# Whole macaron block (ternary FFN, eight linear-attention layers, ternary FFN) as one hand-synchronised five-engine kernel

A Trainium2 kernel in raw Bass, reviewed for correctness before it was run.

## The reference

~~~python
import numpy as np
import jax
import jax.numpy as jnp
def _softmax(x, axis=-1):
    return jax.nn.softmax(x, axis=axis)
def _gelu(x):
    return jax.nn.gelu(x, approximate=True)
def _silu(x):
    return jax.nn.silu(x)
def _sigmoid(x):
    return jax.nn.sigmoid(x)
def _layernorm(x, axis=-1, eps=1e-05):
    m = jnp.mean(x, axis=axis, keepdims=True)
    v = jnp.var(x, axis=axis, keepdims=True)
    return (x - m) / jnp.sqrt(v + eps)
def _scatter_add(tgt, idx, src, axis=0):
    return tgt.at[idx].add(src)
def _segment_sum(src, seg, n):
    return jax.ops.segment_sum(src, seg, n)
kernel_name = 'mk_macaron_d1_jaxref_r8_087d8a'
def setup_inputs(seed: int=0):
    np.random.seed(seed)
    _w = jnp.asarray
    def _L0_attn_setup():
        import jax, jax.numpy as jnp
        import numpy as np
        NUM_BLOCKS = 8
        D = 128
        FF = 512
        B, S = (4, 512)
        EPS_ATTN = 1e-06
        EPS_LN = 1e-06
        def _ln(x, scale, bias):
            m = jnp.mean(x, axis=-1, keepdims=True)
            v = jnp.var(x, axis=-1, keepdims=True)
            return (x - m) * jax.lax.rsqrt(v + EPS_LN) * scale + bias
        def _forward(x, Wq, bq, Wk, bk, Wv, bv, Wo, bo, ln1_s, ln1_b, W1, b1, W2, b2, ln2_s, ln2_b):
            gelu = lambda t: jax.nn.gelu(t, approximate=True)
            fmap = lambda t: jax.nn.elu(t) + 1.0
            for i in range(NUM_BLOCKS):
                residual = x
                Q = fmap(x @ Wq[i] + bq[i])
                K = fmap(x @ Wk[i] + bk[i])
                value = x @ Wv[i] + bv[i]
                KV = jnp.einsum('nsh,nsh->nh', K, value)
                Ksum = jnp.sum(K, axis=1)
                Z = 1.0 / (Q * Ksum[:, None, :] + EPS_ATTN)
                V = Q * KV[:, None, :] * Z
                attn_out = gelu(V @ Wo[i] + bo[i])
                x = _ln(attn_out + residual, ln1_s[i], ln1_b[i])
                residual = x
                h = gelu(x @ W1[i] + b1[i])
                ff_out = gelu(h @ W2[i] + b2[i])
                x = _ln(ff_out + residual, ln2_s[i], ln2_b[i])
            return x
        key = jax.random.key(seed)
        ks = jax.random.split(key, 16)
        g = lambda k, shape, fan: jax.random.normal(k, shape, jnp.float32) * (1.0 / np.sqrt(fan))
        inp = {'x': jax.random.normal(ks[0], (B, S, D), jnp.float32), 'Wq': g(ks[1], (NUM_BLOCKS, D, D), D), 'bq': jnp.zeros((NUM_BLOCKS, D), jnp.float32), 'Wk': g(ks[2], (NUM_BLOCKS, D, D), D), 'bk': jnp.zeros((NUM_BLOCKS, D), jnp.float32), 'Wv': g(ks[3], (NUM_BLOCKS, D, D), D), 'bv': jnp.zeros((NUM_BLOCKS, D), jnp.float32), 'Wo': g(ks[4], (NUM_BLOCKS, D, D), D), 'bo': jnp.zeros((NUM_BLOCKS, D), jnp.float32), 'ln1_s': jnp.ones((NUM_BLOCKS, D), jnp.float32), 'ln1_b': jnp.zeros((NUM_BLOCKS, D), jnp.float32), 'W1': g(ks[5], (NUM_BLOCKS, D, FF), D), 'b1': jnp.zeros((NUM_BLOCKS, FF), jnp.float32), 'W2': g(ks[6], (NUM_BLOCKS, FF, D), FF), 'b2': jnp.zeros((NUM_BLOCKS, D), jnp.float32), 'ln2_s': jnp.ones((NUM_BLOCKS, D), jnp.float32), 'ln2_b': jnp.zeros((NUM_BLOCKS, D), jnp.float32)}
        return inp
    _L0_attn_in = _L0_attn_setup()
    def _L0_ffn_setup():
        import jax, jax.numpy as jnp
        import numpy as np
        EPS = 1e-08
        def _ternary_linear(x, w):
            alpha = jnp.mean(jnp.abs(w))
            w_t = jnp.sign(w) * (jnp.abs(w) > 0.5 * alpha).astype(w.dtype)
            w_q = w + jax.lax.stop_gradient(w_t - w)
            d = x.shape[-1]
            rms = jnp.sqrt(jnp.sum(x * x, axis=-1, keepdims=True)) / jnp.sqrt(jnp.asarray(d, x.dtype))
            x_norm = x / (rms + EPS)
            return jnp.einsum('bsd,fd->bsf', x_norm, w_q)
        key = jax.random.key(seed)
        k1, k2, k3 = jax.random.split(key, 3)
        d_model, d_ff = (128, 512)
        B, S = (4, 512)
        x = jax.random.normal(k1, (B, S, d_model), dtype=jnp.float32)
        w_up = jax.random.normal(k2, (d_ff, d_model), dtype=jnp.float32) * 0.02
        w_down = jax.random.normal(k3, (d_model, d_ff), dtype=jnp.float32) * 0.02
        return {'x': x, 'w_up': w_up, 'w_down': w_down}
    _L0_ffn_in = _L0_ffn_setup()
    _d = {'L0_attn_x': _L0_attn_in['x'], 'L0_attn_Wq': _L0_attn_in['Wq'], 'L0_attn_bq': _L0_attn_in['bq'], 'L0_attn_Wk': _L0_attn_in['Wk'], 'L0_attn_bk': _L0_attn_in['bk'], 'L0_attn_Wv': _L0_attn_in['Wv'], 'L0_attn_bv': _L0_attn_in['bv'], 'L0_attn_Wo': _L0_attn_in['Wo'], 'L0_attn_bo': _L0_attn_in['bo'], 'L0_attn_ln1_s': _L0_attn_in['ln1_s'], 'L0_attn_ln1_b': _L0_attn_in['ln1_b'], 'L0_attn_W1': _L0_attn_in['W1'], 'L0_attn_b1': _L0_attn_in['b1'], 'L0_attn_W2': _L0_attn_in['W2'], 'L0_attn_b2': _L0_attn_in['b2'], 'L0_attn_ln2_s': _L0_attn_in['ln2_s'], 'L0_attn_ln2_b': _L0_attn_in['ln2_b'], 'L0_ffn_w_up': _L0_ffn_in['w_up'], 'L0_ffn_w_down': _L0_ffn_in['w_down']}
    _x0 = _d['L0_attn_x']
    _d['L0_attn_x'] = jax.random.normal(jax.random.fold_in(jax.random.key(seed), 1), (16, 256, 128), dtype=_x0.dtype)
    del _x0
    return _d
def reference(L0_attn_x, L0_attn_Wq, L0_attn_bq, L0_attn_Wk, L0_attn_bk, L0_attn_Wv, L0_attn_bv, L0_attn_Wo, L0_attn_bo, L0_attn_ln1_s, L0_attn_ln1_b, L0_attn_W1, L0_attn_b1, L0_attn_W2, L0_attn_b2, L0_attn_ln2_s, L0_attn_ln2_b, L0_ffn_w_up, L0_ffn_w_down):
    def _L0_attn_ref(x, Wq, bq, Wk, bk, Wv, bv, Wo, bo, ln1_s, ln1_b, W1, b1, W2, b2, ln2_s, ln2_b):
        import jax, jax.numpy as jnp
        import numpy as np
        NUM_BLOCKS = 8
        D = 128
        FF = 512
        B, S = (4, 512)
        EPS_ATTN = 1e-06
        EPS_LN = 1e-06
        def _ln(x, scale, bias):
            m = jnp.mean(x, axis=-1, keepdims=True)
            v = jnp.var(x, axis=-1, keepdims=True)
            return (x - m) * jax.lax.rsqrt(v + EPS_LN) * scale + bias
        def _forward(x, Wq, bq, Wk, bk, Wv, bv, Wo, bo, ln1_s, ln1_b, W1, b1, W2, b2, ln2_s, ln2_b):
            gelu = lambda t: jax.nn.gelu(t, approximate=True)
            fmap = lambda t: jax.nn.elu(t) + 1.0
            for i in range(NUM_BLOCKS):
                residual = x
                Q = fmap(x @ Wq[i] + bq[i])
                K = fmap(x @ Wk[i] + bk[i])
                value = x @ Wv[i] + bv[i]
                KV = jnp.einsum('nsh,nsh->nh', K, value)
                Ksum = jnp.sum(K, axis=1)
                Z = 1.0 / (Q * Ksum[:, None, :] + EPS_ATTN)
                V = Q * KV[:, None, :] * Z
                attn_out = gelu(V @ Wo[i] + bo[i])
                x = _ln(attn_out + residual, ln1_s[i], ln1_b[i])
                residual = x
                h = gelu(x @ W1[i] + b1[i])
                ff_out = gelu(h @ W2[i] + b2[i])
                x = _ln(ff_out + residual, ln2_s[i], ln2_b[i])
            return x
        return _forward(x, Wq, bq, Wk, bk, Wv, bv, Wo, bo, ln1_s, ln1_b, W1, b1, W2, b2, ln2_s, ln2_b)
    def _L0_ffn_ref(x, w_up, w_down):
        import jax, jax.numpy as jnp
        import numpy as np
        EPS = 1e-08
        def _ternary_linear(x, w):
            alpha = jnp.mean(jnp.abs(w))
            w_t = jnp.sign(w) * (jnp.abs(w) > 0.5 * alpha).astype(w.dtype)
            w_q = w + jax.lax.stop_gradient(w_t - w)
            d = x.shape[-1]
            rms = jnp.sqrt(jnp.sum(x * x, axis=-1, keepdims=True)) / jnp.sqrt(jnp.asarray(d, x.dtype))
            x_norm = x / (rms + EPS)
            return jnp.einsum('bsd,fd->bsf', x_norm, w_q)
        h = jax.nn.gelu(_ternary_linear(x, w_up), approximate=False)
        return _ternary_linear(h, w_down)
    x = L0_attn_x
    x = x + 0.5 * _L0_ffn_ref(_layernorm(x, axis=-1), L0_ffn_w_up, L0_ffn_w_down)
    x = x + _L0_attn_ref(_layernorm(x, axis=-1), L0_attn_Wq, L0_attn_bq, L0_attn_Wk, L0_attn_bk, L0_attn_Wv, L0_attn_bv, L0_attn_Wo, L0_attn_bo, L0_attn_ln1_s, L0_attn_ln1_b, L0_attn_W1, L0_attn_b1, L0_attn_W2, L0_attn_b2, L0_attn_ln2_s, L0_attn_ln2_b)
    x = x + 0.5 * _L0_ffn_ref(_layernorm(x, axis=-1), L0_ffn_w_up, L0_ffn_w_down)
    return x
_drawn_inputs = setup_inputs
def setup_inputs(seed=0):
    import zlib
    import numpy as np
    out = dict(_drawn_inputs(seed))
    spreads = {'L0_attn_bq': (0.0, 2.0),
     'L0_attn_bk': (0.0, 2.0),
     'L0_attn_bv': (0.0, 0.44),
     'L0_attn_bo': (0.0, 0.389),
     'L0_attn_ln1_s': (1.0, 0.2),
     'L0_attn_ln1_b': (0.0, 0.317),
     'L0_attn_b1': (0.0, 0.8),
     'L0_attn_b2': (0.0, 0.362),
     'L0_attn_ln2_s': (1.0, 0.2),
     'L0_attn_ln2_b': (0.0, 0.409)}
    factors = {'L0_attn_Wq': 29.368, 'L0_attn_Wk': 24.198}
    for name, (base, spread) in spreads.items():
        noise = np.random.default_rng([zlib.crc32(name.encode()), seed]).standard_normal(out[name].shape)
        drawn = base * np.exp(spread * noise) if base else spread * noise
        out[name] = jnp.asarray(drawn.astype(out[name].dtype))
    for name, factor in factors.items():
        out[name] = (out[name] * factor).astype(out[name].dtype)
    return out
~~~

## The kernel

A first version; none has passed the check yet.

The kernel keeps all 4096 tokens in SBUF as eight tiles of 512 and runs both ternary feed-forward halves and the eight attention layers without a round trip to DRAM. Layers 1 to 7 run in a loop on each engine. Each layer is cut into four ticks that hold tiles at four stages, so PE, ACT, DVE and Pool overlap. Q/K/V and W1 products are split into high and low float32r parts to keep near-fp32 accuracy. Counting semaphores order every hand-over, and the next layer's weights are split and staged while the current layer runs.

~~~python
from contextlib import ExitStack
from types import SimpleNamespace
import concourse.bass as bass
from concourse import mybir
P = 128
LAYERS = 8
SEQ = 256
TILE = 2 * SEQ
NT = 8
BLK = TILE // P
FC = 4
FF = FC * P
TICKS = NT // 2
EPS_ATTN = 1e-6
EPS_LN = 1e-6
EPS_OUTER = 1e-5
EPS_RMS = 1e-8
F32 = mybir.dt.float32
F32R = mybir.dt.float32r
ALU = mybir.AluOpType
ACT = mybir.ActivationFunctionType
AX_X = mybir.AxisListType.X
BQ, BK, BV, BO, LN1S, LN1B, B2, LN2S, LN2B, B1 = (LAYERS * k for k in range(10))
NPAR = B1 + FC * LAYERS
DMA = 16
class Tile:
    def __init__(self, lay, rel):
        self.n = lay * NT + (rel + 1)
        self.layer = lay + rel // NT
        self.slot = rel % NT
        self.par = rel % 2
        self.chunks = lay * (NT * FC) + rel * FC
        self.first = rel % NT == 0
def tick_tiles(lay, tick):
    def tiles(*rels):
        if isinstance(lay, int):
            rels = [r for r in rels if 0 <= lay * NT + r < LAYERS * NT]
        return [Tile(lay, r) for r in rels]
    a = 2 * tick
    return tiles(a, a + 1), tiles(a - 2, a - 1), tiles(a - 4, a - 3), tiles(a - 5)
def at_least(eng, sem, value):
    if not isinstance(value, int) or value > 0:
        eng.wait_ge(sem, value)
def wait_apart(eng, s, sem, value):
    if not isinstance(value, int):
        value = eng.to_reg(value)
        eng.wait_ge(s.consts, 1)
    eng.wait_ge(sem, value)
def column(m, base, layer, k=0, per=1):
    if isinstance(layer, int):
        c = base + layer * per + k
        return m.par[:, c:c + 1]
    return m.par[:, bass.ds(layer * per + (base + k), 1)]
def macaron(nc, x_in, Wq, bq, Wk, bk, Wv, bv, Wo, bo, ln1_s, ln1_b, W1, b1, W2, b2, ln2_s, ln2_b,
            w_up, w_down, ident_in, out):
    x_rows = x_in.rearrange("b s d -> (b s) d").rearrange("(t j p) d -> t p j d", j=BLK, p=P)
    out_rows = out.rearrange("b s d -> (b s) d").rearrange("(t j p) d -> t p j d", j=BLK, p=P)
    W2_rows = W2.rearrange("l (c p) d -> l p c d", p=P)
    with ExitStack() as ctx:
        m, s = SimpleNamespace(), SimpleNamespace()
        def sb(name, shape, dt=F32):
            return ctx.enter_context(nc.sbuf_tensor(name, [P] + shape, dt))
        def sem(name):
            return ctx.enter_context(nc.semaphore(name))
        bank = [ctx.enter_context(nc.psum_tensor(f"bank{i}", [P, TILE], F32)) for i in range(8)]
        m.ps_q, m.ps_k, m.ps_v, m.ps_o, m.ps_h0, m.ps_h1, m.ps_ty, m.ps_tz = bank
        m.ps_h = (m.ps_h0, m.ps_h1)
        m.ident = sb("ident", [P])
        m.ones = sb("ones", [P])
        m.eps = sb("eps", [1])
        m.minus_half = sb("minus_half", [BLK])
        m.plus_half = sb("plus_half", [BLK])
        m.x_tm = sb("x_tm", [NT, BLK, P])
        m.x_fm = sb("x_fm", [NT, TILE])
        m.x_hi = sb("x_hi", [NT, TILE], F32R)
        m.x_lo = sb("x_lo", [NT, TILE], F32R)
        m.par_rows = sb("par_rows", [P])
        m.par = sb("par", [NPAR])
        m.upT = sb("upT", [FC, P], F32R)
        m.downT = sb("downT", [FC, P])
        m.wqkv = [sb(f"wqkv_{x}", [3, P], F32R) for x in ("hi", "lo")]
        m.w1 = [sb(f"w1_{x}", [FC, P], F32R) for x in ("hi", "lo")]
        m.wo = sb("wo", [P])
        m.w2 = sb("w2", [FC, P])
        m.next_qkv = [sb(f"next_qkv_{x}", [3, P], F32R) for x in ("hi", "lo")]
        m.next_w1 = [sb(f"next_w1_{x}", [FC, P], F32R) for x in ("hi", "lo")]
        m.raw_qkv = sb("raw_qkv", [3, P])
        m.raw_w1 = sb("raw_w1", [FC, P])
        m.e_k = sb("e_k", [2, TILE])
        m.e_q = sb("e_q", [2, TILE])
        m.elu_k = sb("elu_k", [2, TILE])
        m.elu_q = sb("elu_q", [2, TILE])
        m.kf = sb("kf", [2, TILE])
        m.kvf = sb("kvf", [2, TILE])
        m.ksum = sb("ksum", [2, 2])
        m.kvacc = sb("kvacc", [2, 2])
        m.kv = sb("kv", [2, 2])
        m.den = sb("den", [2, TILE])
        m.num = sb("num", [2, TILE])
        m.rec = sb("rec", [2, TILE])
        m.nwt = sb("nwt", [2, TILE])
        m.vf = sb("vf", [2, TILE])
        m.y = [sb(f"y{i}", [2, TILE]) for i in (1, 2)]
        m.z = [sb(f"z{i}", [2, BLK, P]) for i in (1, 2)]
        m.st = [sb(f"st{i}", [2, BLK, 6]) for i in (1, 2)]
        m.mv = [sb(f"mv{i}", [2, BLK, 2]) for i in (1, 2)]
        m.ve = [sb(f"ve{i}", [2, BLK]) for i in (1, 2)]
        m.rstd = [sb(f"rstd{i}", [2, BLK]) for i in (1, 2)]
        m.h = sb("h", [2, FC, TILE])
        for name in (
            "setup_loaded consts abs_sums abs_total thresholds above ternary ternary_turned "
            "par_turned setup_kept "
            "raw_qkv_loaded raw_w1_loaded wqkv_loaded wo_loaded w1_loaded w2_loaded "
            "raw_qkv_hi raw_w1_hi next_qkv_split next_w1_split "
            "proj_k proj_q proj_v proj_o ff_up ff_down turned_y1 turned_z1 turned_y2 turned_z2 "
            "exp_k exp_q ksum log_den recip gelu_o gelu_h gelu_ff x1_full x_full "
            "neg_k neg_q expm1_k expm1_q elu_k elu_q kv_acc kv_ready newton_a newton_c v_ready "
            "stats1 mv1 z1 x1_hi stats2 mv2 z2 x_hi "
            "den_ready num_ready y1 y2 ve1 ve2 rstd1 rstd2 x1_split x_split"
        ).split():
            s.__dict__[name] = sem(name)
        f = [ffn_buffers(sb, sem, m, tag) for tag in ("in", "out")]
        d = SimpleNamespace(
            x_rows=x_rows, out_rows=out_rows, ident=ident_in, w_up=w_up, w_down=w_down,
            qkv=(Wq, Wk, Wv), Wo=Wo, W1=W1, W2=W2_rows, b1=b1,
            vectors=((BQ, bq), (BK, bk), (BV, bv), (BO, bo), (LN1S, ln1_s), (LN1B, ln1_b), (B2, b2),
                     (LN2S, ln2_s), (LN2B, ln2_b)))
        block = ctx.enter_context(nc.Block())
        @block.sync
        def _(sp):
            sync_engine(sp, m, s, f, d)
        @block.tensor
        def _(pe):
            tensor_engine(pe, m, s, f)
        @block.scalar
        def _(act):
            scalar_engine(act, m, s, f)
        @block.vector
        def _(dve):
            vector_engine(dve, m, s, f)
        @block.gpsimd
        def _(pool):
            gpsimd_engine(pool, m, s, f)
def ffn_buffers(sb, sem, m, tag):
    f = SimpleNamespace(first=tag == "in")
    if f.first:
        m.zc = [sb(f"zc_{x}", [2, TILE], F32R) for x in ("hi", "lo")]
        m.hsq = sb("hsq", [2, FC, TILE])
        m.hss = sb("hss", [2, TILE])
        m.scale = sb("scale", [2, 8, BLK])
        m.fz = sb("fz", [2, BLK, P])
        m.fst = sb("fst", [2, BLK, 6])
        m.fmv = sb("fmv", [2, BLK, 2])
        m.raw_tern, m.tern, m.below = m.hsq[:, 1, 0:2, :], m.hsq[:, 0, 0:2, :], m.hsq[:, 0, 2:4, :]
        m.abs_row = sb("abs_row", [2])
        m.thr = sb("thr", [2, 2])
    for name in ("loaded stored turned_x x_in stats mv var_eps rstd sd sd_rstd den recip alpha z turned_z z_hi z_lo "
                 "up gelu hsq hss ssq down ms rms rms_eps rms_recip beta x_new stats_c mv_c ve_c rstd_c "
                 "z_c turned_c").split():
        f.__dict__[name] = sem(f"ffn_{tag}_{name}")
    return f
def sync_engine(sp, m, s, f, d):
    fin, fout = f
    sp.dma_start(m.ident[:, :], d.ident).then_inc(s.setup_loaded, DMA)
    sp.dma_start(m.x_tm[:, 0, :, :], d.x_rows[0]).then_inc(fin.loaded, DMA)
    sp.dma_start(m.raw_tern[:, 0, :].rearrange("p (c d) -> p c d", c=FC),
                 d.w_up.rearrange("(c p) d -> p c d", p=P)).then_inc(s.setup_loaded, DMA)
    sp.dma_start(m.raw_tern[:, 1, :], d.w_down).then_inc(s.setup_loaded, DMA)
    for t in range(1, NT):
        sp.dma_start(m.x_tm[:, t, :, :], d.x_rows[t]).then_inc(fin.loaded, DMA)
    for base, v in d.vectors:
        sp.dma_start(m.par_rows[base:base + LAYERS, :], v).then_inc(s.setup_loaded, DMA)
    sp.dma_start(m.par_rows[B1:NPAR, :], d.b1.rearrange("l (c p) -> (l c) p", p=P)).then_inc(s.setup_loaded, DMA)
    def load_raw(lay):
        for i, w in enumerate(d.qkv):
            sp.dma_start(m.raw_qkv[:, i, :], w[lay]).then_inc(s.raw_qkv_loaded, DMA)
        sp.dma_start(m.raw_w1[:, :, :].rearrange("p c d -> p (c d)"), d.W1[lay]).then_inc(s.raw_w1_loaded, DMA)
    def switch_qkv(lay):
        wait_apart(sp, s, s.next_qkv_split, lay + 1)
        if not isinstance(lay, int):
            wait_apart(sp, s, s.proj_v, lay * NT)
        for i in range(2):
            sp.dma_start(m.wqkv[i][:, :, :].bitcast(F32), m.next_qkv[i][:, :, :].bitcast(F32)).then_inc(s.wqkv_loaded, DMA)
    def switch_wo(lay, src):
        if not isinstance(lay, int):
            wait_apart(sp, s, s.proj_o, lay * NT)
        sp.dma_start(m.wo[:, :], src).then_inc(s.wo_loaded, DMA)
    def switch_ff(lay, src):
        wait_apart(sp, s, s.next_w1_split, lay + 1)
        if not isinstance(lay, int):
            wait_apart(sp, s, s.ff_down, lay * NT)
        for i in range(2):
            sp.dma_start(m.w1[i][:, :, :].bitcast(F32), m.next_w1[i][:, :, :].bitcast(F32)).then_inc(s.w1_loaded, DMA)
        sp.dma_start(m.w2[:, :, :], src).then_inc(s.w2_loaded, DMA)
    load_raw(0)
    switch_qkv(0)
    switch_wo(0, d.Wo[0])
    switch_ff(0, d.W2[0])
    with sp.Fori(1, LAYERS) as lay:
        row = bass.ds(lay, 1)
        for i, w in enumerate(d.qkv):
            sp.dma_start(m.raw_qkv[:, i, :], w[row].rearrange("l p d -> p (l d)")).then_inc(s.raw_qkv_loaded, DMA)
        sp.dma_start(m.raw_w1[:, :, :].rearrange("p c d -> p (c d)"),
                     d.W1[row].rearrange("l p d -> p (l d)")).then_inc(s.raw_w1_loaded, DMA)
        switch_qkv(lay)
        switch_wo(lay, d.Wo[row].rearrange("l p d -> p (l d)"))
        switch_ff(lay, d.W2[row].rearrange("l p c d -> p (l c) d"))
    with sp.Fori(0, NT) as t:
        wait_apart(sp, s, fout.x_new, t + 1)
        sp.dma_start(d.out_rows[bass.ds(t, 1)].rearrange("t p j d -> p (t j) d"),
                     m.x_tm[:, bass.ds(t, 1), :, :].rearrange("p t j d -> p (t j) d")).then_inc(fout.stored, DMA)
    sp.wait_ge(fout.stored, DMA * NT)
def transpose_tile(pe, bank, src, m):
    for j in range(BLK):
        last = pe.transpose(bank[:, j * P:(j + 1) * P], src(j), m.ident[:, :])
    return last
def split_product(pe, bank, w_hi, w_lo, x_hi, x_lo):
    pe.matmul(bank[:, :], w_hi, x_hi, start=True, stop=False)
    pe.matmul(bank[:, :], w_hi, x_lo, start=False, stop=False)
    return pe.matmul(bank[:, :], w_lo, x_hi, start=False, stop=True)
def tensor_engine(pe, m, s, f):
    pe.wait_ge(s.setup_loaded, DMA * 13)
    pe.transpose(m.ps_q[:, 0:NPAR], m.par_rows[0:NPAR, :], m.ident[0:NPAR, 0:NPAR]).then_inc(s.par_turned, 1)
    pe.wait_ge(s.consts, 1)
    pe.wait_ge(s.abs_sums, 2)
    pe.matmul(m.ps_k[:, 0:2], m.ones[:, :], m.abs_row[:, :], start=True, stop=True).then_inc(s.abs_total, 1)
    for w, dst in ((0, m.ps_v), (1, m.ps_o)):
        pe.wait_ge(s.ternary, w + 1)
        for c in range(FC):
            last = pe.transpose(dst[:, c * P:(c + 1) * P], m.tern[:, w, c * P:(c + 1) * P], m.ident[:, :])
        last.then_inc(s.ternary_turned, 1)
    pe.wait_ge(s.setup_kept, 3)
    tensor_ffn(pe, m, s, f[0])
    for tick in range(TICKS):
        tensor_tick(pe, m, s, f, 0, tick)
    with pe.Fori(1, LAYERS) as lay:
        for tick in range(TICKS):
            tensor_tick(pe, m, s, f, lay, tick)
    for tick in range(TICKS - 1):
        tensor_tick(pe, m, s, f, LAYERS, tick)
    tensor_ffn(pe, m, s, f[1])
def tensor_tick(pe, m, s, f, lay, tick):
    A, B, C, D = tick_tiles(lay, tick)
    start = lay == 0 if isinstance(lay, int) else False
    def project(T):
        if T.first:
            pe.wait_ge(s.wqkv_loaded, T.layer * (2 * DMA) + 2 * DMA)
        pe.wait_ge(s.x_split, T.n)
        if start and T.first:
            pe.wait_ge(f[0].x_new, NT)
            pe.wait_ge(f[0].ms, NT)
        x_hi, x_lo = m.x_hi[:, T.slot, :], m.x_lo[:, T.slot, :]
        for i, bank, read, done in ((1, m.ps_k, s.elu_k, s.proj_k), (0, m.ps_q, s.elu_q, s.proj_q),
                                    (2, m.ps_v, s.kv_acc, s.proj_v)):
            at_least(pe, read, T.n - 1)
            split_product(pe, bank, m.wqkv[0][:, i, :], m.wqkv[1][:, i, :], x_hi, x_lo).then_inc(done, 1)
    def project_o(T, bank_free):
        if T.first:
            pe.wait_ge(s.wo_loaded, T.layer * DMA + DMA)
        pe.wait_ge(s.v_ready, T.n)
        for sem, n in bank_free:
            at_least(pe, sem, n)
        pe.matmul(m.ps_o[:, :], m.wo[:, :], m.vf[:, T.par, :], start=True, stop=True).then_inc(s.proj_o, 1)
    def up(T, c):
        if c == 0:
            if T.first:
                pe.wait_ge(s.w1_loaded, T.layer * (2 * DMA) + 2 * DMA)
            pe.wait_ge(s.x1_split, T.n)
        at_least(pe, s.gelu_h, T.chunks + (c - 1))
        split_product(pe, m.ps_h[c % 2], m.w1[0][:, c, :], m.w1[1][:, c, :],
                      m.x_hi[:, T.slot, :], m.x_lo[:, T.slot, :]).then_inc(s.ff_up, 1)
    def down(T, c, bank_free):
        if c == 0:
            if T.first:
                pe.wait_ge(s.w2_loaded, T.layer * DMA + DMA)
            for sem, n in bank_free:
                at_least(pe, sem, n)
        pe.wait_ge(s.gelu_h, T.chunks + (c + 1))
        mm = pe.matmul(m.ps_o[:, :], m.w2[:, c, :], m.h[:, T.par, c, :], start=c == 0, stop=c == FC - 1)
        if c == FC - 1:
            mm.then_inc(s.ff_down, 1)
    def turn_y(T, i, free):
        pe.wait_ge((s.y1, s.y2)[i], T.n)
        for sem, n in free:
            at_least(pe, sem, n)
        y = m.y[i][:, T.par, :]
        transpose_tile(pe, m.ps_ty, lambda j: y[:, j * P:(j + 1) * P], m).then_inc((s.turned_y1, s.turned_y2)[i], 1)
    def turn_z(T, i, free):
        pe.wait_ge((s.z1, s.z2)[i], T.n)
        for sem, n in free:
            at_least(pe, sem, n)
        transpose_tile(pe, m.ps_tz, lambda j: m.z[i][:, T.par, j, :], m).then_inc((s.turned_z1, s.turned_z2)[i], 1)
    def b_count(sem, k):
        return [(sem, B[k].n)] if len(B) > k else []
    def c_count(sem, k):
        return [(sem, C[k].n)] if len(C) > k else []
    def d_count(sem, more=0):
        return [(sem, D[0].n + more)] if D else []
    def prior(sem):
        return [(sem, B[0].n - 1 if B else LAYERS * NT)]
    for T in A:
        project(T)
    if B:
        project_o(B[0], d_count(s.gelu_ff))
    if D:
        turn_y(D[0], 1, [(s.z2, D[0].n - 1)] + prior(s.z1))
    if C:
        up(C[0], 0)
        up(C[0], 1)
    if B:
        project_o(B[1], b_count(s.gelu_o, 0))
    if C:
        up(C[0], 2)
        down(C[0], 0, b_count(s.gelu_o, 1) + [(s.gelu_ff, C[0].n - 1)])
    if B:
        turn_y(B[0], 0, d_count(s.z2) + [(s.z1, B[0].n - 1)])
    if C:
        up(C[0], 3)
        down(C[0], 1, [])
    if D:
        turn_z(D[0], 1, [(s.x_full, D[0].n + (NT - 1))] + prior(s.x1_full))
    if C:
        down(C[0], 2, [])
        down(C[0], 3, [])
        up(C[1], 0)
        up(C[1], 1)
    if B:
        turn_y(B[1], 0, b_count(s.z1, 0))
    if C:
        up(C[1], 2)
    if B:
        turn_z(B[0], 0, d_count(s.x_full, NT) + [(s.x1_full, B[0].n - 1)])
    if C:
        down(C[1], 0, c_count(s.gelu_ff, 0))
        up(C[1], 3)
        down(C[1], 1, [])
        turn_y(C[0], 1, b_count(s.z1, 1) + d_count(s.z2))
        down(C[1], 2, [])
    if B:
        turn_z(B[1], 0, b_count(s.x1_full, 0))
    if C:
        down(C[1], 3, [])
        turn_z(C[0], 1, b_count(s.x1_full, 1) + d_count(s.x_full, NT))
def tensor_ffn(pe, m, s, f):
    ps_down = (m.ps_q, m.ps_o)
    def enter(t):
        if f.first:
            return
        pe.wait_ge(s.x_full, LAYERS * NT + t + 1)
        at_least(pe, f.x_in, t)
        transpose_tile(pe, m.ps_k, lambda j: m.x_fm[:, t, j * P:(j + 1) * P], m).then_inc(f.turned_x, 1)
    def turn(t):
        pe.wait_ge(f.z, t + 1)
        at_least(pe, f.z_lo, t)
        if t == 0 and not f.first:
            pe.wait_ge(s.z2, LAYERS * NT)
            pe.wait_ge(s.gelu_h, LAYERS * NT * FC)
        transpose_tile(pe, m.ps_ty, lambda j: m.fz[:, t % 2, j, :], m).then_inc(f.turned_z, 1)
    def up(t):
        pe.wait_ge(f.z_lo, t + 1)
        for c in range(FC):
            at_least(pe, f.gelu, FC * t + c - 1)
            pe.matmul(m.ps_h[c % 2][:, :], m.upT[:, c, :], m.zc[0][:, t % 2, :], start=True, stop=False)
            pe.matmul(m.ps_h[c % 2][:, :], m.upT[:, c, :], m.zc[1][:, t % 2, :], start=False,
                      stop=True).then_inc(f.up, 1)
    def down(t):
        at_least(pe, f.x_new, t - 1)
        if t == 0 and not f.first:
            pe.wait_ge(s.gelu_ff, LAYERS * NT)
            pe.wait_ge(s.elu_q, LAYERS * NT)
        pe.wait_ge(f.gelu, FC * (t + 1))
        for j in range(BLK):
            for c in range(FC):
                last = pe.matmul(ps_down[t % 2][:, j * P:(j + 1) * P], m.h[:, t % 2, c, j * P:(j + 1) * P],
                                 m.downT[:, c, :], start=c == 0, stop=c == FC - 1)
        last.then_inc(f.down, 1)
    def squares(t):
        pe.wait_ge(f.hss, t + 1)
        at_least(pe, f.ms, t)
        for j in range(BLK):
            last = pe.matmul(m.ps_v[:, j:j + 1], m.hss[:, t % 2, j * P:(j + 1) * P], m.ones[:, 0:1],
                             start=True, stop=True)
        last.then_inc(f.ssq, 1)
    def turn_c(t):
        pe.wait_ge(f.z_c, t + 1)
        at_least(pe, s.x_full, t)
        transpose_tile(pe, m.ps_tz, lambda j: m.z[0][:, t % 2, j, :], m).then_inc(f.turned_c, 1)
    for t in range(NT + 2):
        if t < NT:
            enter(t)
            turn(t)
        if 1 <= t <= NT:
            up(t - 1)
            down(t - 1)
            squares(t - 1)
        if t >= 2 and f.first:
            turn_c(t - 2)
def scalar_engine(act, m, s, f):
    scalar_ffn(act, m, s, f[0])
    for tick in range(TICKS):
        scalar_tick(act, m, s, 0, tick)
    with act.Fori(1, LAYERS) as lay:
        for tick in range(TICKS):
            scalar_tick(act, m, s, lay, tick)
    for tick in range(TICKS - 1):
        scalar_tick(act, m, s, LAYERS, tick)
    scalar_ffn(act, m, s, f[1])
def scalar_tick(act, m, s, lay, tick):
    A, B, C, D = tick_tiles(lay, tick)
    def log_den(T):
        wait_apart(act, s, s.den_ready, T.n)
        act.activation(m.rec[:, T.par, :], m.den[:, T.par, :], ACT.Ln, bias=m.eps[:, 0:1]).then_inc(s.log_den, 1)
    def recip(T):
        wait_apart(act, s, s.log_den, T.n)
        act.activation(m.rec[:, T.par, :], m.rec[:, T.par, :], ACT.Exp, scale=-1.0).then_inc(s.recip, 1)
    def exp(T, which):
        e, neg, done = ((m.e_k, s.neg_k, s.exp_k), (m.e_q, s.neg_q, s.exp_q))[which]
        wait_apart(act, s, neg, T.n)
        act.activation(e[:, T.par, :], e[:, T.par, :], ACT.Exp).then_inc(done, 1)
    def sum_k(T):
        wait_apart(act, s, s.elu_k, T.n)
        for b in range(2):
            cols = slice(b * SEQ, (b + 1) * SEQ)
            act.activation(m.kf[:, T.par, cols], m.elu_k[:, T.par, cols], ACT.Identity, bias=1.0,
                           accum_out=m.ksum[:, T.par, b:b + 1]).then_inc(s.ksum, 1)
    def gelu(T, bank, ready, n, dst, bias, done):
        wait_apart(act, s, ready, n)
        act.activation(dst, bank[:, :], ACT.Gelu_apprx_tanh, bias=bias).then_inc(done, 1)
    def gelu_o(T):
        gelu(T, m.ps_o, s.proj_o, T.n, m.y[0][:, T.par, :], column(m, BO, T.layer), s.gelu_o)
    def gelu_h(T, c):
        gelu(T, m.ps_h[c % 2], s.ff_up, T.chunks + (c + 1), m.h[:, T.par, c, :],
             column(m, B1, T.layer, c, FC), s.gelu_h)
    def gelu_ff(T):
        gelu(T, m.ps_o, s.ff_down, T.n, m.y[1][:, T.par, :], column(m, B2, T.layer), s.gelu_ff)
    def full(T, i):
        wait_apart(act, s, (s.turned_z1, s.turned_z2)[i], T.n)
        act.activation(m.x_fm[:, T.slot, :], m.ps_tz[:, :], ACT.Identity,
                       bias=column(m, (LN1B, LN2B)[i], T.layer),
                       scale=column(m, (LN1S, LN2S)[i], T.layer)).then_inc((s.x1_full, s.x_full)[i], 1)
    if B:
        log_den(B[0])
    if A:
        exp(A[0], 0)
    if B:
        log_den(B[1])
    if A:
        exp(A[0], 1)
    for T in B:
        recip(T)
    if A:
        exp(A[1], 0)
        sum_k(A[0])
        exp(A[1], 1)
        sum_k(A[1])
    if B:
        gelu_o(B[0])
    if C:
        gelu_h(C[0], 0)
        gelu_h(C[0], 1)
    if B:
        gelu_o(B[1])
    if C:
        gelu_h(C[0], 2)
        gelu_h(C[0], 3)
    if D:
        full(D[0], 1)
    if C:
        gelu_ff(C[0])
        gelu_h(C[1], 0)
        gelu_h(C[1], 1)
        gelu_h(C[1], 2)
    if B:
        full(B[0], 0)
    if C:
        gelu_h(C[1], 3)
    if B:
        full(B[1], 0)
    if C:
        gelu_ff(C[1])
        full(C[0], 1)
def scalar_ffn(act, m, s, f):
    def z_hi(t):
        act.wait_ge(f.turned_z, t + 1)
        act.activation(m.zc[0][:, t % 2, :], m.ps_ty[:, :], ACT.Copy).then_inc(f.z_hi, 1)
    def gelu(t):
        for c in range(FC):
            act.wait_ge(f.up, FC * t + c + 1)
            if t >= 2 and c == 0:
                act.wait_ge(f.down, t - 1)
                act.wait_ge(f.hsq, t - 1)
            act.activation(m.h[:, t % 2, c, :], m.ps_h[c % 2][:, :], ACT.Gelu).then_inc(f.gelu, 1)
    def full(t):
        act.wait_ge(f.turned_c, t + 1)
        act.activation(m.x_fm[:, t, :], m.ps_tz[:, :], ACT.Copy).then_inc(s.x_full, 1)
    for t in range(NT + 2):
        if t < NT:
            z_hi(t)
        if 1 <= t <= NT:
            gelu(t - 1)
        if t >= 2 and f.first:
            full(t - 2)
def block_stats(dve, src, st, done):
    for j in range(BLK):
        last = dve.bn_stats(st[:, j, :], src(j))
    last.then_inc(done, 1)
def block_means(dve, s, st, mv, ready, n, done):
    wait_apart(dve, s, ready, n)
    for j in range(BLK):
        last = dve.bn_aggr(mv[:, j, :], st[:, j, :])
    last.then_inc(done, 1)
def normalise(dve, dst, src, mv, scale, done):
    for j in range(BLK):
        last = dve.tensor_scalar(dst[:, j, :], src(j), mv[:, j, 0:1], scale[:, j:j + 1], ALU.subtract, ALU.mult)
    last.then_inc(done, 1)
def vector_engine(dve, m, s, f):
    dve.wait_ge(s.setup_loaded, DMA * 13)
    for w in range(2):
        dve.tensor_reduce(m.abs_row[:, w:w + 1], m.raw_tern[:, w, :], AX_X, ALU.add,
                          apply_absolute_value=True).then_inc(s.abs_sums, 1)
    dve.wait_ge(s.abs_total, 1)
    for i, half in enumerate((0.5, -0.5)):
        dve.tensor_scalar(m.thr[:, i, :], m.ps_k[:, 0:2], 1.0 / (FF * P), half, ALU.mult,
                          ALU.mult).then_inc(s.thresholds, 1)
    dve.wait_ge(s.thresholds, 2)
    for w in range(2):
        dve.tensor_scalar(m.below[:, w, :], m.raw_tern[:, w, :], m.thr[:, 1, w:w + 1], None,
                          ALU.is_lt).then_inc(s.above, 1)
    for w in range(2):
        dve.wait_ge(s.above, w + 1)
        dve.scalar_tensor_tensor(m.tern[:, w, :], m.raw_tern[:, w, :], m.thr[:, 0, w:w + 1], m.below[:, w, :],
                                 ALU.is_gt, ALU.subtract).then_inc(s.ternary, 1)
    dve.wait_ge(s.par_turned, 1)
    dve.tensor_copy(m.par[:, :], m.ps_q[:, 0:NPAR]).then_inc(s.setup_kept, 1)
    for w, dst, bank in ((0, m.upT, m.ps_v), (1, m.downT, m.ps_o)):
        dve.wait_ge(s.ternary_turned, w + 1)
        dve.tensor_copy(dst[:, :, :].rearrange("p c d -> p (c d)"), bank[:, :]).then_inc(s.setup_kept, 1)
    vector_ffn(dve, m, s, f[0])
    for tick in range(TICKS):
        vector_tick(dve, m, s, 0, tick)
    with dve.Fori(1, LAYERS) as lay:
        for tick in range(TICKS):
            vector_tick(dve, m, s, lay, tick)
    for tick in range(TICKS - 1):
        vector_tick(dve, m, s, LAYERS, tick)
    vector_ffn(dve, m, s, f[1])
def vector_tick(dve, m, s, lay, tick):
    A, B, C, D = tick_tiles(lay, tick)
    def negative(T, which):
        e, bank, base, proj, done = ((m.e_k, m.ps_k, BK, s.proj_k, s.neg_k), (m.e_q, m.ps_q, BQ, s.proj_q, s.neg_q))[which]
        dve.wait_ge(proj, T.n)
        dve.tensor_scalar(e[:, T.par, :], bank[:, :], column(m, base, T.layer), 0.0, ALU.add, ALU.min).then_inc(done, 1)
    def elu(T, which):
        e, bank, dst, base, exp, expm1, done = (
            (m.e_k, m.ps_k, m.elu_k, BK, s.exp_k, s.expm1_k, s.elu_k),
            (m.e_q, m.ps_q, m.elu_q, BQ, s.exp_q, s.expm1_q, s.elu_q))[which]
        dve.wait_ge(exp, T.n)
        dve.tensor_scalar(e[:, T.par, :], e[:, T.par, :], 1.0, None, ALU.subtract).then_inc(expm1, 1)
        at_least(dve, s.num_ready, T.n - 2)
        dve.wait_ge(expm1, T.n)
        dve.scalar_tensor_tensor(dst[:, T.par, :], bank[:, :], column(m, base, T.layer), e[:, T.par, :],
                                 ALU.add, ALU.max).then_inc(done, 1)
    def sum_kv(T):
        dve.wait_ge(s.elu_k, T.n)
        dve.wait_ge(s.proj_v, T.n)
        for b in range(2):
            cols = slice(b * SEQ, (b + 1) * SEQ)
            last = dve.scalar_tensor_tensor(m.kvf[:, T.par, cols], m.elu_k[:, T.par, cols], 1.0, m.ps_v[:, cols],
                                            ALU.add, ALU.mult, accum_out=m.kvacc[:, T.par, b:b + 1])
        last.then_inc(s.kv_acc, 1)
    def kv(T):
        dve.wait_ge(s.ksum, T.n * 2)
        dve.wait_ge(s.kv_acc, T.n)
        dve.scalar_tensor_tensor(m.kv[:, T.par, :], m.ksum[:, T.par, :], column(m, BV, T.layer),
                                 m.kvacc[:, T.par, :], ALU.mult, ALU.add).then_inc(s.kv_ready, 1)
    def newton_a(T):
        dve.wait_ge(s.recip, T.n)
        dve.scalar_tensor_tensor(m.nwt[:, T.par, :], m.den[:, T.par, :], EPS_ATTN, m.rec[:, T.par, :],
                                 ALU.add, ALU.mult).then_inc(s.newton_a, 1)
    def newton_c(T):
        dve.wait_ge(s.newton_a, T.n)
        dve.scalar_tensor_tensor(m.rec[:, T.par, :], m.nwt[:, T.par, :], 2.0, m.rec[:, T.par, :],
                                 ALU.subtract, ALU.mult).then_inc(s.newton_c, 1)
    def newton_v(T):
        dve.wait_ge(s.num_ready, T.n)
        dve.wait_ge(s.newton_c, T.n)
        dve.scalar_tensor_tensor(m.vf[:, T.par, :], m.num[:, T.par, :], -1.0, m.rec[:, T.par, :],
                                 ALU.mult, ALU.mult).then_inc(s.v_ready, 1)
    def source(j):
        return m.ps_ty[:, j * P:(j + 1) * P]
    def stats(T, i):
        dve.wait_ge((s.turned_y1, s.turned_y2)[i], T.n)
        block_stats(dve, source, m.st[i][:, T.par], (s.stats1, s.stats2)[i])
        block_means(dve, s, m.st[i][:, T.par], m.mv[i][:, T.par], (s.stats1, s.stats2)[i], T.n, (s.mv1, s.mv2)[i])
    def z(T, i):
        dve.wait_ge((s.rstd1, s.rstd2)[i], T.n)
        normalise(dve, m.z[i][:, T.par], source, m.mv[i][:, T.par], m.rstd[i][:, T.par], (s.z1, s.z2)[i])
    def hi(T, i):
        full, done, more = ((s.x1_full, s.x1_hi, 0), (s.x_full, s.x_hi, NT))[i]
        dve.wait_ge(full, T.n + more)
        dve.tensor_copy(m.x_hi[:, T.slot, :], m.x_fm[:, T.slot, :]).then_inc(done, 1)
    for k in range(2):
        if A:
            negative(A[k], 0)
            negative(A[k], 1)
            elu(A[k], 0)
            elu(A[k], 1)
            sum_kv(A[k])
        if B:
            newton_a(B[k])
            newton_c(B[k])
            newton_v(B[k])
    for T in A:
        kv(T)
    if D:
        stats(D[0], 1)
        z(D[0], 1)
    if B:
        stats(B[0], 0)
    if B:
        z(B[0], 0)
    if D:
        hi(D[0], 1)
    if B:
        stats(B[1], 0)
        z(B[1], 0)
        hi(B[0], 0)
    if C:
        stats(C[0], 1)
        z(C[0], 1)
    if B:
        hi(B[1], 0)
    if C:
        hi(C[0], 1)
def vector_ffn(dve, m, s, f):
    eps_var, rstd, sd, den, recip, alpha, ms, beta = range(8)
    def source(t):
        return lambda j: m.x_tm[:, t, j, :]
    def enter(t):
        if f.first:
            dve.wait_ge(f.loaded, DMA * (t + 1))
        else:
            dve.wait_ge(f.turned_x, t + 1)
            x = m.x_tm[:, t, :, :].rearrange("p j d -> p (j d)")
            dve.tensor_tensor(x, m.ps_k[:, :], x, ALU.add).then_inc(f.x_in, 1)
            dve.wait_ge(f.x_in, t + 1)
        block_stats(dve, source(t), m.fst[:, t % 2], f.stats)
        block_means(dve, s, m.fst[:, t % 2], m.fmv[:, t % 2], f.stats, t + 1, f.mv)
    def normal(t):
        sc = m.scale[:, t % 2]
        dve.wait_ge(f.den, t + 1)
        dve.reciprocal(sc[:, recip, :], sc[:, den, :]).then_inc(f.recip, 1)
        dve.wait_ge(f.recip, t + 1)
        dve.tensor_tensor(sc[:, alpha, :], sc[:, recip, :], sc[:, rstd, :], ALU.mult).then_inc(f.alpha, 1)
        dve.wait_ge(f.alpha, t + 1)
        normalise(dve, m.fz[:, t % 2], source(t), m.fmv[:, t % 2], sc[:, alpha, :], f.z)
    def low(t):
        dve.wait_ge(f.z_hi, t + 1)
        dve.tensor_tensor(m.zc[1][:, t % 2, :], m.ps_ty[:, :], m.zc[0][:, t % 2, :].bitcast(F32),
                          ALU.subtract).then_inc(f.z_lo, 1)
    def sum_squares(t):
        dve.wait_ge(f.hsq, t + 1)
        at_least(dve, f.ssq, t - 1)
        dve.tensor_reduce(m.hss[:, t % 2, :], m.hsq[:, t % 2, :, :].rearrange("p c t -> p t c"), AX_X,
                          ALU.add).then_inc(f.hss, 1)
        dve.wait_ge(f.ssq, t + 1)
        dve.tensor_scalar(m.scale[:, t % 2, ms, :], m.ps_v[:, 0:BLK], 1.0 / FF, None, ALU.mult).then_inc(f.ms, 1)
    def residual(t):
        sc = m.scale[:, t % 2]
        dve.wait_ge(f.rms_eps, t + 1)
        dve.reciprocal(sc[:, ms, :], sc[:, ms, :]).then_inc(f.rms_recip, 1)
        dve.wait_ge(f.rms_recip, t + 1)
        dve.tensor_scalar(sc[:, beta, :], sc[:, ms, :], 0.5, None, ALU.mult).then_inc(f.beta, 1)
        dve.wait_ge(f.beta, t + 1)
        dve.wait_ge(f.down, t + 1)
        bank = (m.ps_q, m.ps_o)[t % 2]
        for j in range(BLK):
            last = dve.scalar_tensor_tensor(m.x_tm[:, t, j, :], bank[:, j * P:(j + 1) * P], sc[:, beta, j:j + 1],
                                            m.x_tm[:, t, j, :], ALU.mult, ALU.add)
        last.then_inc(f.x_new, 1)
    def to_attention(t):
        dve.wait_ge(f.x_new, t + 1)
        block_stats(dve, source(t), m.st[0][:, t % 2], f.stats_c)
        block_means(dve, s, m.st[0][:, t % 2], m.mv[0][:, t % 2], f.stats_c, t + 1, f.mv_c)
        dve.wait_ge(f.rstd_c, t + 1)
        normalise(dve, m.z[0][:, t % 2], source(t), m.mv[0][:, t % 2], m.rstd[0][:, t % 2], f.z_c)
    def hi(t):
        dve.wait_ge(s.x_full, t + 1)
        dve.tensor_copy(m.x_hi[:, t, :], m.x_fm[:, t, :]).then_inc(s.x_hi, 1)
    for t in range(NT + 2):
        if t < NT:
            enter(t)
            normal(t)
            low(t)
        if 1 <= t <= NT:
            sum_squares(t - 1)
            residual(t - 1)
        if f.first and 1 <= t <= NT:
            to_attention(t - 1)
        if f.first and t >= 2:
            hi(t - 2)
def gpsimd_engine(pool, m, s, f):
    pool.memset(m.ones[:, :], 1.0)
    pool.memset(m.eps[:, :], EPS_ATTN)
    pool.memset(m.minus_half[:, :], -0.5)
    pool.memset(m.plus_half[:, :], 0.5).then_inc(s.consts, 1)
    pool.wait_ge(s.consts, 1)
    split_weights(pool, m, s, 0)
    gpsimd_ffn(pool, m, s, f[0])
    for tick in range(TICKS - 1):
        gpsimd_tick(pool, m, s, 0, tick)
    with pool.Fori(1, LAYERS) as lay:
        gpsimd_tick(pool, m, s, lay, -1)
        split_weights(pool, m, s, lay)
        for tick in range(TICKS - 1):
            gpsimd_tick(pool, m, s, lay, tick)
    for tick in range(-1, TICKS - 1):
        gpsimd_tick(pool, m, s, LAYERS, tick)
    gpsimd_ffn(pool, m, s, f[1])
def split_weights(pool, m, s, lay):
    for raw, pair, loaded, per, hi, done, moved in (
            (m.raw_qkv, m.next_qkv, s.raw_qkv_loaded, 3, s.raw_qkv_hi, s.next_qkv_split, s.wqkv_loaded),
            (m.raw_w1, m.next_w1, s.raw_w1_loaded, 1, s.raw_w1_hi, s.next_w1_split, s.w1_loaded)):
        wait_apart(pool, s, loaded, lay * (per * DMA) + per * DMA)
        if not isinstance(lay, int):
            wait_apart(pool, s, moved, lay * (2 * DMA))
        pool.tensor_copy(pair[0][:, :, :], raw[:, :, :]).then_inc(hi, 1)
        wait_apart(pool, s, hi, lay + 1)
        pool.tensor_tensor(pair[1][:, :, :], raw[:, :, :], pair[0][:, :, :].bitcast(F32),
                           ALU.subtract).then_inc(done, 1)
def inverse_root(pool, m, s, dst, tmp, var, eps, ready, n, mid, done):
    wait_apart(pool, s, ready, n)
    pool.tensor_scalar(tmp, var, eps, None, ALU.add).then_inc(mid, 1)
    wait_apart(pool, s, mid, n)
    pool.tensor_tensor(dst, tmp, m.minus_half[:, :], ALU.pow).then_inc(done, 1)
def gpsimd_tick(pool, m, s, lay, tick):
    A, B, C, D = tick_tiles(lay, tick)
    def add_residual(T, i):
        wait_apart(pool, s, (s.gelu_o, s.gelu_ff)[i], T.n)
        y = m.y[i][:, T.par, :]
        pool.tensor_tensor(y, y, m.x_fm[:, T.slot, :], ALU.add).then_inc((s.y1, s.y2)[i], 1)
    def rstd(T, i):
        inverse_root(pool, m, s, m.rstd[i][:, T.par, :], m.ve[i][:, T.par, :], m.mv[i][:, T.par, :, 1], EPS_LN,
                     (s.mv1, s.mv2)[i], T.n, (s.ve1, s.ve2)[i], (s.rstd1, s.rstd2)[i])
    def low(T, i):
        hi, done, more = ((s.x1_hi, s.x1_split, 0), (s.x_hi, s.x_split, NT))[i]
        wait_apart(pool, s, hi, T.n + more)
        pool.tensor_tensor(m.x_lo[:, T.slot, :], m.x_fm[:, T.slot, :], m.x_hi[:, T.slot, :].bitcast(F32),
                           ALU.subtract).then_inc(done, 1)
    def ratio(T):
        for sums, dst, elu_q, ready, n, done in ((m.ksum, m.den, s.elu_q, s.ksum, T.n * 2, s.den_ready),
                                                 (m.kv, m.num, s.elu_q, s.kv_ready, T.n, s.num_ready)):
            wait_apart(pool, s, elu_q, T.n)
            wait_apart(pool, s, ready, n)
            for b in range(2):
                cols = slice(b * SEQ, (b + 1) * SEQ)
                last = pool.tensor_scalar(dst[:, T.par, cols], m.elu_q[:, T.par, cols], 1.0, sums[:, T.par, b:b + 1],
                                          ALU.add, ALU.mult)
            last.then_inc(done, 1)
    for T in D:
        add_residual(T, 1)
    if B:
        add_residual(B[0], 0)
    for T in D:
        rstd(T, 1)
    if B:
        rstd(B[0], 0)
        add_residual(B[1], 0)
    for T in D:
        low(T, 1)
    if B:
        rstd(B[1], 0)
    if C:
        add_residual(C[0], 1)
    if B:
        low(B[0], 0)
    if C:
        rstd(C[0], 1)
    if B:
        low(B[1], 0)
    for T in A:
        ratio(T)
    if C:
        low(C[0], 1)
def gpsimd_ffn(pool, m, s, f):
    eps_var, rstd, sd, den, recip, alpha, ms, beta = range(8)
    def scales(t):
        sc = m.scale[:, t % 2]
        var = m.fmv[:, t % 2, :, 1]
        inverse_root(pool, m, s, sc[:, rstd, :], sc[:, eps_var, :], var, EPS_OUTER, f.mv, t + 1, f.var_eps, f.rstd)
        pool.tensor_tensor(sc[:, sd, :], var, m.plus_half[:, :], ALU.pow).then_inc(f.sd, 1)
        pool.wait_ge(f.sd, t + 1)
        pool.wait_ge(f.rstd, t + 1)
        pool.tensor_tensor(sc[:, sd, :], sc[:, sd, :], sc[:, rstd, :], ALU.mult).then_inc(f.sd_rstd, 1)
        pool.wait_ge(f.sd_rstd, t + 1)
        pool.tensor_scalar(sc[:, den, :], sc[:, sd, :], EPS_RMS, None, ALU.add).then_inc(f.den, 1)
    def squares(t):
        pool.wait_ge(f.gelu, FC * (t + 1))
        at_least(pool, f.hss, t - 1)
        pool.tensor_tensor(m.hsq[:, t % 2, :, :], m.h[:, t % 2, :, :], m.h[:, t % 2, :, :], ALU.mult).then_inc(f.hsq, 1)
    def rms(t):
        sc = m.scale[:, t % 2]
        pool.wait_ge(f.ms, t + 1)
        pool.tensor_tensor(sc[:, ms, :], sc[:, ms, :], m.plus_half[:, :], ALU.pow).then_inc(f.rms, 1)
        pool.wait_ge(f.rms, t + 1)
        pool.tensor_scalar(sc[:, ms, :], sc[:, ms, :], EPS_RMS, None, ALU.add).then_inc(f.rms_eps, 1)
    def rstd_c(t):
        inverse_root(pool, m, s, m.rstd[0][:, t % 2, :], m.ve[0][:, t % 2, :], m.mv[0][:, t % 2, :, 1], EPS_OUTER,
                     f.mv_c, t + 1, f.ve_c, f.rstd_c)
    def low(t):
        pool.wait_ge(s.x_hi, t + 1)
        pool.tensor_tensor(m.x_lo[:, t, :], m.x_fm[:, t, :], m.x_hi[:, t, :].bitcast(F32),
                           ALU.subtract).then_inc(s.x_split, 1)
    for t in range(NT + 2):
        if t < NT:
            scales(t)
        if 1 <= t <= NT:
            squares(t - 1)
            rms(t - 1)
        if f.first and 1 <= t <= NT:
            rstd_c(t - 1)
        if f.first and t >= 2:
            low(t - 2)
_INS = ["x", "Wq", "bq", "Wk", "bk", "Wv", "bv", "Wo", "bo", "ln1_s", "ln1_b", "W1", "b1", "W2", "b2",
        "ln2_s", "ln2_b"]
_FFN = ["w_up", "w_down"]
def kernel(**inputs):
    import numpy as np
    import concourse.bacc as bacc
    from concourse.bass_utils import run_bass_kernel_spmd
    nc = bacc.Bacc("TRN2", target_bir_lowering=False, num_devices=1)
    given = [(n, inputs[f"L0_attn_{n}"]) for n in _INS] + [(n, inputs[f"L0_ffn_{n}"]) for n in _FFN]
    given.append(("identity", np.eye(P, dtype=np.float32)))
    arrays, args = {}, []
    for name, value in given:
        a = np.ascontiguousarray(value)
        arrays[f"in_{name}"] = a
        args.append(nc.dram_tensor(f"in_{name}", a.shape, mybir.dt.from_np(a.dtype), kind="ExternalInput").ap())
    x = arrays["in_x"]
    args.append(nc.dram_tensor("out_0", x.shape, F32, kind="ExternalOutput").ap())
    macaron(nc, *args)
    return run_bass_kernel_spmd(nc, [arrays], core_ids=[0]).results[0]["out_0"]
~~~

## The check

The check is the build for the chip, then a run in the instruction-level simulator with its race detector on. The run must end, and the outputs must be finite and agree with the reference within bounds. The ways it can end:

A. it passes
B. a data race: two accesses to the same memory (SBUF, PSUM or DRAM) that nothing orders, a PSUM bank conflict among them
C. a semaphore race: a wait that different increments can meet, or an increment or clear that is not ordered with a wait and can change what the wait sees
D. deadlock or hang: instructions wait on each other for ever, whether the build finds the cycle, the simulator stops, or the run times out
E. NaN or inf turns up in an output or on the way
F. wrong values: finite, but they differ from the reference by more than the check allows
G. a read of memory that was never written or still holds another tile's data, or an access out of bounds
H. the build refuses the kernel: no space, an operand or instruction that the hardware rules do not allow, or a check of the builder such as low-precision accumulation
I. the chip stops the program with an error

## The review, before the run

**Least trusted: input loads.** Eight x loads on the SP queue share `fin.loaded`, and DVE waits with `dve.wait_ge(f.loaded, DMA * (t + 1))` while later loads may be in flight. The Trainium skill's DMA page says two in-flight DMAs on one semaphore can satisfy such a wait early, because each engine posts its own +1. All eight transfers have the same shape and queue, so a detector that treats a queue as ordered accepts this; a stricter one reports C. Every other DMA wait asks for the full outstanding total: 13 setup loads × 16, `lay * 48 + 48`, `2 * DMA` per layer, and all eight stores.

**Weights.** SP reloads `raw_qkv` and `raw_w1` only after the previous `next_qkv_split` and `next_w1_split`. `wqkv` is replaced after `proj_v >= lay*NT`, `wo` after `proj_o`, and `w1`/`w2` after `ff_down`. Pool overwrites the staging pair only after `moved >= lay * 32`. Pool splits layer `lay` after tick 3 of `lay-1`. PE's first projection waits for that split, and nothing in tick 3 needs PE's next tick, so there is no cycle.

**PSUM banks.**
- `ps_o` is shared by `project_o` and `down`. At layer 0 tick 2 `d_count(s.gelu_ff)` is empty, but PE already waited on `y1` of tile 1, which follows `gelu_o`.
- `ps_tz` at layer 0 tick 1 has no explicit wait on the last entry `full(7)`. ACT runs it before `gelu_o`, which precedes `y1`, `turn_y` and `z1`, so it is ordered.
- `ps_ty` users run D0, B0, B1, C0, and each waits for the previous `z1` or `z2`. In the FFN, ACT reads it before DVE through `z_hi`, and PE's next turn waits on `z_lo`.
- `ps_h` waits on `gelu_h >= chunks + c - 1`, which is the chunk two back.
- `ps_q`, `ps_k` and `ps_v` wait on `elu_q`, `elu_k` and `kv_acc` of the tile before.

**Double-buffered SBUF.** Pool's `den` and `num` for A0 overwrite B0's. Pool has already waited on `gelu_o(B0)`, which follows `newton_v(B0)`. `elu_k` and `elu_q` reuse waits on `num_ready >= T.n - 2`, which follows `ksum`. `y`, `z`, `vf`, `h`, `rstd` and `mv` are protected by PE order or the next tile's wait. Same-engine read-after-write has its own wait (`expm1`, `newton_a`, `stats`, `ve`, `log_den`).

**Deadlock and counts.** One steady tick, traced on PE against ACT, DVE and Pool, has no cycle. Layer 0's filtered ticks and the three drain ticks at `LAYERS` also close. `x_full` reaches 8 + 64 = 72, which `LAYERS * NT + t + 1` expects at t = 7. `gelu_h` ends at 256. Pool's tick −1 names the same tiles as tick 3 of the layer before.

**Space and initialisation.** SBUF comes to about 204,000 bytes per partition against about 212,992 usable. PSUM is exactly eight banks. There are 139 named semaphores. `par_rows` loads 104 rows and only those are read. `raw_tern`, `tern` and `below` are disjoint parts of `hsq` and are finished before the first squares.

**Numerics.** The ELU form max(x, exp(min(x,0))−1) is right. `den + eps` stays positive, and a Newton step refines exp(−ln). The RMS of the normalised input is `sd*rstd`. The gelu variants and the three epsilons match the reference. Q's step near exp(x) ≈ 2⁻²⁵ can flip a few elements over eight layers, which leaves some risk of F.

**Build doubts.** The float32r weights reach `wqkv` and `w1` through a DMA bitcast to F32, which a rounding rule could refuse. `rearrange("l p d -> p (l d)")` merges a size-one dynamic dimension. Per-partition scalars use register-held columns. No rule on the pages forbids any of these.

Chances: A 0.50, B 0.06, C 0.16, D 0.04, E 0.01, F 0.10, G 0.02, H 0.10, I 0.01.

Forecast: A

## The result

The version passed the check.

## Why

The passing run shows no race, hang, refusal or out-of-bounds value. The lines below explain why the risky places hold.

**Input loads.** `dve.wait_ge(f.loaded, DMA * (t + 1))` is, until the last tile, a partial wait on a semaphore shared by eight loads. DVE reaches it only after `dve.wait_ge(s.setup_loaded, DMA * 13)`. SP issues the vector loads and the `b1` load after all eight x loads, on the same queue. The Trainium skill's DMA page says a completion increment lands only after every earlier write of the same SDMA engine. The `b1` load covers 32 partitions, so by that page's rule it runs on all 16 engines. By inference the x tiles have landed before the first partial wait. Had the x loads been issued last, only the waits on `f.loaded` would guard them.

**Weight staging.** SP replaces `wqkv` only after `wait_apart(sp, s, s.proj_v, lay * NT)`. Pool rewrites the staging pair only after `wait_apart(pool, s, moved, lay * (2 * DMA))`. Each load wait asks for the full total due, and the next layer's loads are issued only after its waiter has passed. The same order also follows from Pool's tick −1, whose `ratio` waits on `elu_q` of tiles that PE projects after its own wait on `wqkv_loaded`.

**ELU buffers.** On DVE, `elu(A[1])` stands before `newton_v(B[1])`, which waits on `num_ready`, so nothing later in that tick protects `elu_q`. The line `at_least(dve, s.num_ready, T.n - 2)` does. `num_ready` for the tile two back comes after Pool read `elu_q` and after both `ksum` increments, hence after ACT read `elu_k`. Without it, DVE could overwrite the second tile's half while Pool's `ratio` still reads it; for `A[0]`, ACT's `log_den(B[1])` ahead of `exp(A[0], 1)` already gives the order.

**Ratio buffers.** Pool overwrites `den` and `num` after `add_residual` has waited for `gelu_o` of the same-parity tile. That follows `proj_o`, then `v_ready`, so every Newton step on the old values is done. The same chain protects `rec` and `vf`.

**Shared banks at the seams.** `ps_tz` passes from the first FFN to layer 0 without a direct wait. DVE's FFN `hi(7)` waits for `x_full` at 8 before any `z1`, and PE waits for `z1` before `turn_z`. `ps_q`, `ps_o` and `ps_v` are closed by `pe.wait_ge(f[0].x_new, NT)` and `pe.wait_ge(f[0].ms, NT)`. These two repeat an order already there: PE's FFN `turn_c(7)` waits for `z_c` at 8, which DVE raises only after `x_new` and `ms` have reached 8.

**Tick bookkeeping.** The filter `0 <= lay * NT + r < LAYERS * NT` removes absent tiles at both ends. Three drain ticks then run B of 62 and 63, C of 60 to 63, and D of 59, 61 and 63, counting tiles from 0. Pool is offset by one tick, but its tick −1 names the tiles of the preceding layer's tick 3. `x_full` ends at 8 + 64 = 72, as the last FFN expects.

**Numbers.** `newton_c` leaves the negated refined reciprocal, and the `-1.0` in `newton_v` restores the sign. The value bias enters once per sequence as `ksum * bv + kvacc`, which equals adding it to every value row.

**Not settled.** The run does not show how far the outputs stood from the bounds, how the detector treats several loads on one semaphore, or whether each `wait_apart` separator is needed. No variant with a wait or a low-order product removed is shown, so those effects are not run.

## On a chip

No chip run is shown. The skill's DMA page makes shared completion counts a hazard on silicon, and here only the queue order behind the setup wait closes it, by inference. Activation accuracy is also open: the ScalarE page measures `Exp` up to 165 ULP off, and nothing shown says that the simulator reproduces this.

## The review in hindsight

The forecast was right. What decided it was following each reused buffer through transitive chains, such as `den` back through `gelu_o` to `newton_v(B0)`. Counting the load totals and the drain ticks also closed most race and hang suspicions with specific lines.

One step was weaker than it looked: "DVE waits with `dve.wait_ge(f.loaded, DMA * (t + 1))` while later loads may be in flight". It overlooked that DVE first waits for `s.setup_loaded` at 208, whose last loads are issued behind every x load on the same queue. With the page's ordered-write rule, that largely removes the hazard to which it gave 0.16. It left the question to the detector's strictness.

For `ps_tz` it relied on ACT running `full(7)` before `gelu_o`. That order holds, and a second chain exists through DVE's wait on `x_full` in the FFN `hi`.

## What to carry to other kernels

In a hand-synchronised pipeline, for every buffer used again find the last reader on each engine and a chain of waits from that reader to the next writer; a distant wait may suffice, but write the chain out. Do this separately where phases join and where the first and last ticks have tiles filtered out. When several DMAs share a semaphore and a wait asks for less than the outstanding total, look for an earlier full-count wait on a DMA issued after them on the same queue, and check that it and they all run on all 16 SDMA engines, before judging it; otherwise wait for the full total or give each in-flight slot its own semaphore.
